# A change to a kernel

A Trainium2 kernel in raw Bass. Each change is traced through the code before it is run; then its result is given, and at the end why.

## The inputs

From the reference program:

~~~python
kernel_name = 'mk_decoder_postln_d4_seqx_r4_945b3a'
~~~

The reference program's inputs, by name, type and shape:

~~~text
x: float32 [16, 128, 256]
ctx_1024: float32 [16, 128, 256]
L0_attn_qkv_w: float32 [256, 768]
L0_attn_qkv_b: float32 [768]
L0_attn_out_w: float32 [256, 256]
L0_attn_out_b: float32 [256]
L0_attn_proj: float32 [16, 16, 64]
L0_xattn_Wq: float32 [256, 256]
L0_xattn_Wk: float32 [256, 256]
L0_xattn_Wv: float32 [256, 256]
L0_ffn_ln1_w: float32 [256]
L0_ffn_ln1_b: float32 [256]
L0_ffn_in_proj_w: float32 [768, 256]
L0_ffn_in_proj_b: float32 [768]
L0_ffn_out_proj_w: float32 [256, 256]
L0_ffn_out_proj_b: float32 [256]
L0_ffn_ln2_w: float32 [256]
L0_ffn_ln2_b: float32 [256]
L0_ffn_router_w: float32 [8, 256]
L0_ffn_w1: float32 [8, 256, 512]
L0_ffn_w2: float32 [8, 512, 256]
L1_attn_norm_w: float32 [256]
L1_attn_Wq: float32 [256, 256]
L1_attn_Wk: float32 [256, 128]
L1_attn_Wv: float32 [256, 128]
L1_attn_Wo: float32 [256, 256]
L1_attn_gate: float32 []
L1_attn_log_temperature: float32 []
L1_xattn_w: float32 [1, 1, 256]
L1_xattn_u: float32 [1, 1, 256]
L1_ffn_wr: float32 [256]
L1_ffn_br: float32 []
L1_ffn_W1: float32 [8, 256, 1024]
L1_ffn_b1: float32 [8, 1024]
L1_ffn_W2: float32 [8, 1024, 256]
L1_ffn_b2: float32 [8, 256]
L2_attn_qkv_w: float32 [256, 768]
L2_attn_c1: float32 []
L2_attn_c2: float32 []
L2_attn_conv1_w: float32 [4, 1, 3]
L2_attn_gn_g: float32 [4]
L2_attn_gn_b: float32 [4]
L2_attn_conv2_w: float32 [1, 4, 3]
L2_attn_conv2_b: float32 [1]
L2_attn_ch_w1: float32 [256, 64]
L2_attn_ch_b1: float32 [64]
L2_attn_ch_w2: float32 [64, 256]
L2_attn_ch_b2: float32 [256]
L2_attn_proj_w: float32 [256, 256]
L2_attn_proj_b: float32 [256]
L2_xattn_Wq: float32 [256, 256]
L2_xattn_bq: float32 [256]
L2_xattn_Wk: float32 [256, 256]
L2_xattn_bk: float32 [256]
L2_xattn_Wv: float32 [256, 256]
L2_xattn_bv: float32 [256]
L2_xattn_Wo: float32 [256, 256]
L2_xattn_bo: float32 [256]
L2_ffn_router_w: float32 [8, 256]
L2_ffn_router_bias: float32 [8]
L2_ffn_sw1: float32 [256, 512]
L2_ffn_sw3: float32 [256, 512]
L2_ffn_sw2: float32 [512, 256]
L2_ffn_ew1: float32 [8, 256, 256]
L2_ffn_ew2: float32 [8, 256, 256]
L3_attn_in_proj_w: float32 [1024, 256]
L3_attn_conv_w: float32 [512, 1, 4]
L3_attn_conv_b: float32 [512]
L3_attn_x_proj_w: float32 [544, 512]
L3_attn_dt_proj_w: float32 [512, 512]
L3_attn_dt_proj_b: float32 [512]
L3_attn_A_log: float32 [512, 16]
L3_attn_D: float32 [512]
L3_attn_out_proj_w: float32 [256, 512]
L3_ffn_k0: bool [512, 1024]
L3_ffn_k1: bool [1024, 1024]
L3_ffn_k2: bool [1024, 256]
L3_ffn_s0: float32 []
L3_ffn_s1: float32 []
L3_ffn_s2: float32 []
~~~

## The kernel

This version passes the check below. Parts that the changes do not touch are left out, as marked.

~~~python
from contextlib import ExitStack
import concourse.bass as bass
from concourse import mybir
F32 = mybir.dt.float32
BF16 = mybir.dt.bfloat16
I32 = mybir.dt.int32
U8 = mybir.dt.uint8
ALU = mybir.AluOpType
ACT = mybir.ActivationFunctionType
AX_X = mybir.AxisListType.X
P = 128
NB = 4
D = 256
FT = D // P
T = NB * P
NH, DH = 16, 16
SLOT = 32
SHIFT_ROW = 16
EPS = 1e-5
BIG = float(2.0 ** 100)
EXPERTS = 8
SEQUENCES = 16
PAIR_DONE = [2, 2, 4, 4]
class Chain:
    def __init__(self, eng, sem):
        self.eng, self.sem, self.n = eng, sem, 0
# ... lines 27 to 34 left out
class Net:
    def __init__(self, nc, cx, params, cols, consts):
        self.nc, self.cx, self.params, self.cols = nc, cx, params, cols
        def sb(name, shape, dt=F32):
            return cx.enter_context(nc.sbuf_tensor(name, shape, dt))
        self.x = sb("x_tokens", [P, NB, D])
        self.xT = sb("x_features", [P, FT, T])
        self.ctx = sb("ctx_tokens", [P, NB, D])
        self.ctxT = sb("ctx_features", [P, FT, T])
        self.r = sb("residual_sum", [P, NB, D])
        self.stats = sb("ln_stats", [P, NB, 6])
        self.mv = sb("ln_mean_var", [P, NB, 2])
        self.var = sb("ln_var_eps", [P, NB])
        self.rvar = sb("ln_inverse_var", [P, NB])
        self.rstd = sb("ln_rstd", [P, NB])
        self.spare = sb("table_load_output", [P, 8])
        self.table_loads = 0
        self.turn_next = False
        self.ident = sb("identity", [P, P])
        self.identb = sb("identity_bf16", [P, P], BF16)
        self.mates_qk = sb("mates_bias_qk", [P, 4, P], BF16)
        self.mates_kq = sb("mates_bias_kq", [P, 4, P], BF16)
        self.keep_kq = sb("causal_keep_kq", [P, P])
        self.causal_qk = sb("causal_bias_qk", [P, 4, P], BF16)
        self.causal_kq = sb("causal_bias_kq", [P, 4, P], BF16)
# ... lines 60 to 69 stand in the diff
        return lambda name, shape, dt=F32: sub.enter_context(
            self.nc.sbuf_tensor(f"{self.stage}_{name}", shape, dt))
    def signals(self, n):
        assert n <= len(self.pool)
        return self.pool[:n]
# ... lines 75 to 77 left out
    def weights(self, sub):
        self.stage = sub
        at, out = 0, {}
        for name, n in self.cols[sub]:
            out[name] = self.w_room[SUBLAYERS.index(sub) % 2][:, at:at + n]
            at += n
        return out
def tiles(ap, k):
    return ap.rearrange("p (k n) -> p k n", k=k)
def seq(b):
    return slice(b * P, (b + 1) * P)
def transposes(pe, net, src, banks, done, src_ready=None):
    for b in range(NB):
        if src_ready is not None:
            pe.wait_ge(src_ready, b + 1)
        for f in range(FT):
            mm = pe.transpose(net.banks[banks[f]][:, seq(b)], src[:, b, f * P:(f + 1) * P], net.ident[:])
            if b == NB - 1:
                mm.then_inc(done, 1)
def project(pe, out, w, src, m, start=True, stop=True):
    k = w.shape[1]
    for f in range(k):
        mm = pe.matmul(out, w[:, f, m * P:(m + 1) * P], src[:, f, :], start=start and f == 0,
                       stop=stop and f == k - 1)
    return mm
def project_tokens(pe, out, srcT, b, w, start=True, stop=True):
    k = w.shape[1]
    for f in range(k):
        mm = pe.matmul(out, srcT[:, f, seq(b)], w[:, f, :], start=start and f == 0,
# ... lines 107 to 110 left out
class Finish:
    def __init__(self, net, signals, banks=(0, 1)):
        self.net, self.banks = net, banks
        self.var_ready, self.rstd_ready, self.x_ready, self.xT_in_psum = signals
    def run_dve(self, dve, chain, add):
        net, nc = self.net, self.net.nc
        for b in range(NB):
            chain(add(b))
            chain.step(nc.vector.bn_stats(net.stats[:, b, :], net.r[:, b, :]))
        chain.settle()
        aggregate_dve(net, chain)
        nc.vector.reciprocal(net.rvar[:], net.var[:]).then_inc(self.var_ready, 1)
        dve.wait_ge(self.rstd_ready, 1)
        for b in range(NB):
            nc.vector.tensor_scalar(net.x[:, b, :], net.r[:, b, :], net.mv[:, b, 0:1],
                                    net.rstd[:, b:b + 1], ALU.subtract, ALU.mult).then_inc(self.x_ready, 1)
        if net.turn_next:
            dve.wait_ge(self.xT_in_psum, 2)
            nc.vector.tensor_copy(net.xT[:, 1, :], net.banks[self.banks[1]][:])
    def run_act(self, act):
        net, nc = self.net, self.net.nc
        load_table(net, ACT.Sqrt)
        act.wait_ge(self.var_ready, 1)
        nc.scalar.activation(net.rstd[:], net.rvar[:], ACT.Sqrt).then_inc(self.rstd_ready, 1)
        if net.turn_next:
            act.wait_ge(self.xT_in_psum, 1)
            nc.scalar.copy(net.xT[:, 0, :], net.banks[self.banks[0]][:])
    def run_pe(self, pe):
        net = self.net
        if net.turn_next:
            transposes(pe, net, net.x, self.banks, self.xT_in_psum, self.x_ready)
def load_table(net, func):
    net.table_loads += 1
    at = net.table_loads % 8
    net.nc.scalar.activation(net.spare[:, at:at + 1], net.ident[:, 0:1], func)
def aggregate_dve(net, chain):
    nc = net.nc
    for b in range(NB):
        chain.step(nc.vector.bn_aggr(net.mv[:, b, :], net.stats[:, b, :]))
# ... lines 150 to 279 stand in the diff
    wqk, wv, wo = tiles(w["wqk"], FT), tiles(w["wv"], FT), tiles(w["wo"], FT)
    proj = tiles(w["proj"], 8)
    with ExitStack() as sub:
        sb = net.scratch(sub)
        qk = sb("qk", [P, 4, T])
        prime = net.e_room[:, 0:16 * T].rearrange("p (t m n) -> p t m n", t=2, m=8)
        scores = [sb(f"scores{i}", [P, 2, 8, P]) for i in range(2)]
        den = sb("denominator", [P, NH])
        context = sb("context", [P, NB, D])
        contextT = sb("contextT", [P, FT, T])
# ... lines 290 to 296 stand in the diff
            @block.sync
            def _(sp):
                prefetch(sp)
            @block.tensor
            def _(pe):
                pe.wait_ge(net.ready["l0_attn"], 16)
                for m in range(4):
                    project(pe, net.banks[2 + m][:], wqk, net.xT, m).then_inc(qk_in_psum, 1)
                for b in range(NB):
                    project_tokens(pe, half(net, (6, 7), b), net.xT, b, wv).then_inc(v_in_psum, 1)
# ... lines 307 to 315 left out
                pe.wait_ge(v_ready, NB)
                def score(b):
                    for u in range(2):
                        n = 2 * b + u
                        if n >= 2:
                            pe.wait_ge(scores_ready, 2 * (n - 1))
                        for i in range(4):
                            for j in range(2):
                                rows = slice(64 * j, 64 * j + 64)
                                mm = pe.matmul(net.banks[2 * (n % 2) + j][:, seq(i)],
                                               prime[rows, 1, 4 * u + i, seq(b)],
                                               prime[rows, 0, 4 * u + i, seq(b)], start=True, stop=True,
                                               tile_position=(64 * j, 0))
                                if i == 3:
# ... lines 330 to 346 stand in the diff
                for b in range(NB):
                    project_tokens(pe, net.banks[Y[b]][:, 0:D], contextT, b, wo).then_inc(y_ready, 1)
                finish.run_pe(pe)
            @block.scalar
            def _(act):
                act.wait_ge(net.ready["l0_attn"], 16)
                for m in range(4):
                    act.wait_ge(qk_in_psum, m + 1)
                    nc.scalar.activation(qk[:, m, :], net.banks[2 + m][:], ACT.Identity,
                                         bias=w["bqk"][:, m:m + 1]).then_inc(qk_ready, 1)
                for pair in range(8):
# ... lines 358 to 363 stand in the diff
            @block.vector
            def _(dve):
                chain = Chain(dve, dve_steps)
                dve.wait_ge(net.ready["l0_attn"], 16)
                for b in range(NB):
                    dve.wait_ge(v_in_psum, PAIR_DONE[b])
                    nc.vector.tensor_tensor(net.v1[:, b, :, 0:DH],
                                            half(net, (6, 7), b).rearrange("p (h d) -> p h d", h=NH),
                                            w["bv"].rearrange("p (h d) -> p h d", h=NH),
                                            ALU.add).then_inc(v_ready, 1)
                for pair in range(8):
                    dve.wait_ge(prime_in_psum, 2 * pair + 2)
                    nc.vector.tensor_scalar(prime[:, 1, pair, :], net.banks[2 + (2 * pair + 1) % 4][:], 0.0,
# ... lines 377 to 383 stand in the diff
                            pairs = slice(4 * (n % 2), 4 * (n % 2) + 4)
                            nc.vector.tensor_tensor(scores[b % 2][:, j, pairs, :],
                                                    net.banks[2 * (n % 2) + j][:].rearrange(
                                                        "p (h q) -> p h q", h=4),
                                                    net.keep_kq[:].unsqueeze(1).broadcast_to([P, 4, P]),
# ... lines 389 to 406 stand in the diff
                def add(b):
                    dve.wait_ge(y_ready, b + 1)
                    return nc.vector.tensor_tensor(net.r[:, b, :], xb[:, b, :], net.banks[Y[b]][:, 0:D],
                                                   ALU.add)
                finish.run_dve(dve, chain, add)
            @block.gpsimd
            def _(pool):
                pool.wait_ge(net.ready["l0_attn"], 16)
                nc.gpsimd.tensor_tensor(xb[:], net.x[:], w["bo"].unsqueeze(1).broadcast_to([P, NB, D]),
                                        ALU.add).then_inc(xb_ready, 1)
    net.end_sublayer()
def l0_xattn(net, prefetch):
    nc = net.nc
# ... lines 420 to 429 stand in the diff
                prefetch(sp)
            @block.tensor
            def _(pe):
                pe.wait_ge(net.ready["l0_xattn"], 16)
                for m in range(4):
                    project(pe, net.banks[2 + m][:], wk, net.ctxT, m).then_inc(qk_in_psum, 1)
                for b in range(NB):
                    project_tokens(pe, half(net, (6, 7), b), net.ctxT, b, wv).then_inc(v_in_psum, 1)
                for m in range(4):
                    pe.wait_ge(k_ready, m + 1)
                    project(pe, net.banks[2 + m][:], wq, net.xT, m).then_inc(qk_in_psum, 1)
                pe.wait_ge(q_ready, 4)
                pe.wait_ge(v_ready, NB)
                heads.run_pe(pe)
                finish.run_pe(pe)
            @block.scalar
            def _(act):
                act.wait_ge(net.ready["l0_xattn"], 16)
                load_table(net, ACT.Exp)
                for m in range(4):
                    act.wait_ge(qk_in_psum, m + 1)
                    nc.scalar.activation(heads.kT[:, m, :], net.banks[2 + m][:], ACT.Relu,
                                         bias=w["one_rows"][:, 0:1]).then_inc(k_ready, 1)
                for m in range(4):
                    act.wait_ge(qk_in_psum, m + 5)
                    nc.scalar.activation(heads.qT[:, m, :], net.banks[2 + m][:],
                                         ACT.Relu).then_inc(q_ready, 1)
                heads.run_act(act)
                finish.run_act(act)
            @block.vector
            def _(dve):
                chain = Chain(dve, dve_steps)
                for b in range(NB):
                    dve.wait_ge(v_in_psum, PAIR_DONE[b])
                    nc.vector.tensor_scalar(net.v1[:, b, :, 0:DH],
                                            half(net, (6, 7), b).rearrange("p (h d) -> p h d", h=NH),
                                            0.0, None, ALU.max).then_inc(v_ready, 1)
                heads.run_dve(dve, chain)
                def add(b):
                    dve.wait_ge(heads.context_ready, b + 1)
                    return nc.vector.tensor_tensor(net.r[:, b, :], net.x[:, b, :],
                                                   heads.context[:, b, :], ALU.add)
                finish.run_dve(dve, chain, add)
# ... lines 473 to 509 stand in the diff
            def _(sp):
                prefetch(sp)
            @block.tensor
            def _(pe):
                pe.wait_ge(net.ready["l0_ffn_attention"], 16)
                transposes(pe, net, normed, (0, 1), hT_in_psum, h_ready)
                pe.wait_ge(hT0_ready, 1)
                pe.wait_ge(hT1_ready, 1)
                for m in range(4):
                    project(pe, net.banks[2 + m][:], wk, net.xT, m).then_inc(qk_in_psum, 1)
                for b in range(NB):
                    project_tokens(pe, half(net, (6, 7), b), net.xT, b, wv).then_inc(v_in_psum, 1)
                for m in range(4):
                    pe.wait_ge(k_ready, m + 1)
                    project(pe, net.banks[2 + m][:], wq, net.xT, m).then_inc(qk_in_psum, 1)
                pe.wait_ge(q_ready, 4)
                pe.wait_ge(v_ready, NB)
                heads.run_pe(pe)
                back.run_pe(pe)
                transposes(pe, net, normed, (0, 1), h2T_in_psum, h2_ready)
            @block.scalar
            def _(act):
# ... lines 532 to 535 left out
                load_table(net, ACT.Exp)
                act.wait_ge(hT_in_psum, 1)
                nc.scalar.activation(net.xT[:, 0, :], net.banks[0][:], ACT.Identity,
                                     scale=w["ln1_w"][:, 0:1],
# ... lines 540 to 554 left out
                nc.scalar.activation(net.xT[:, 0, :], net.banks[0][:], ACT.Identity,
                                     scale=w["ln2_w"][:, 0:1],
# ... lines 557 to 603 left out
class Experts:
    HIDDEN, OUT = (1, 2, 3), ((4, 5), (6, 7))
    def __init__(self, net, sub, name, signals, n_hidden, func, bias=None, slots=EXPERTS):
        self.net, self.n, self.func, self.bias, self.slots = net, n_hidden, func, bias, slots
        (self.hidden_in_psum, self.hidden_ready, self.out_in_psum, self.out_taken) = signals
        self.hidden = [net.scratch(sub)(f"hidden{i}", [P, n_hidden, T])
                       for i in range(2)]
        loop = next(part for part in LOOPS if name in part)
        self.loads = 16 * (1 + [s for s in loop if s in RUN and s in EXPERT_NETS].index(name))
    def w1(self, e):
        at = (e % self.slots) * self.n * 2 * D
        return tiles(self.net.e_room[:, at:at + self.n * D], FT)
    def w2(self, e):
        at = (e % self.slots) * self.n * 2 * D + self.n * D
        return tiles(self.net.e_room[:, at:at + self.n * D], self.n)
    def run_pe(self, pe, before_out=None):
        net = self.net
# ... lines 621 to 642 left out
    def run_act(self, act):
        for e in range(EXPERTS):
            if e >= 2:
                act.wait_ge(self.out_in_psum, NB * (e - 1))
            for m in range(self.n):
                n = e * self.n + m
                act.wait_ge(self.hidden_in_psum, n + 1)
                kw = {"bias": self.bias[:, n:n + 1]} if self.bias is not None else {}
                self.net.nc.scalar.activation(self.hidden[e % 2][:, m, :],
                                              self.net.banks[self.HIDDEN[n % 3]][:], self.func,
                                              **kw).then_inc(self.hidden_ready, 1)
    def run_dve(self, dve, gates, base):
        net = self.net
# ... lines 656 to 688 left out
def l0_ffn_experts(net, prefetch):
# ... lines 690 to 692 left out
    with ExitStack() as sub:
        sb = net.scratch(sub)
        logits_in_psum, shifted_ready, exp_ready, dve_steps = net.signals(12)[8:]
        finish = Finish(net, net.signals(8)[4:])
        experts = Experts(net, sub, "l0_ffn_experts", net.signals(4), 4, ACT.Gelu)
        mx, total = sb("logit_max", [P, NB]), sb("exp_sum", [P, NB])
# ... lines 699 to 701 left out
        with nc.Block() as block:
# ... lines 703 to 706 left out
            def _(pe):
                pe.wait_ge(net.ready["l0_ffn_experts"], 16)
                for b in range(NB):
                    mm = project_tokens(pe, logits[:, b, :], net.xT, b, router)
# ... lines 711 to 736 left out
Q_HEADS, KV_HEADS, HD = 4, 2, 64
def l1_attn(net, prefetch):
    nc = net.nc
    w = net.weights("l1_attn")
    wq, wkv, wo = (tiles(w[n], FT) for n in ("wq", "wkv", "wo"))
    with ExitStack() as sub:
        sb = net.scratch(sub)
        normed = sb("normed", [P, NB, D])
# ... lines 745 to 750 left out
        mx = sb("score_max", [P, NB, 2, 2])
        negT = sb("negmaxT", [P, P])
        probs = sb("probs", [P, 2, NB, 2, P])
        rec = sb("inverse_sum", [P, NB, Q_HEADS])
        context = sb("context", [P, NB, D])
        contextT = sb("contextT", [P, FT, T])
# ... lines 757 to 761 left out
        finish = Finish(net, net.signals(4))
        HT, QKV, UNIT_T, SCORES, NEG_T = (0, 1), (2, 3, 4, 5), (6, 7, 0), ((2, 3), (4, 5)), 1
        SHIFTED, SUMS, CT, Y = ((6, 7), (2, 3)), (4, 5, 0, 1), (6, 7), (2, 3, 4, 5)
# ... lines 765 to 940 left out
        sb = net.scratch(sub)
# ... lines 942 to 951 left out
        finish = Finish(net, net.signals(4))
# ... lines 953 to 1050 left out
        sb = net.scratch(sub)
        dve_steps = net.signals(9)[8]
        finish = Finish(net, net.signals(8)[4:])
# ... lines 1054 to 1104 left out
def l2_attn(net, prefetch):
    nc = net.nc
    w = net.weights("l2_attn")
    wqk, wv, wo, ch_w1 = (tiles(w[n], FT) for n in ("wqk", "wv", "wo", "ch_w1"))
    c1, c2, conv2_b = w["c1"], w["c2"], w["conv2_b"]
    ROWS = slice(0, CT_)
    with ExitStack() as sub:
        sb = net.scratch(sub)
# ... lines 1113 to 1134 left out
        finish = Finish(net, net.signals(4))
        QK, V, SMALL, CHANNEL, Y = (2, 3, 4, 5), (6, 7), 0, 1, (2, 3, 4, 5)
        small, channel = net.banks[SMALL], net.banks[CHANNEL]
        with nc.Block() as block:
# ... lines 1139 to 1142 left out
            def _(pe):
# ... lines 1144 to 1149 left out
                for f in range(FT):
                    mm = pe.matmul(channel[0:64, 0:NB], ch_w1[:, f, :], mean[:, f, :],
# ... lines 1152 to 1154 left out
                for f in range(FT):
                    mm = pe.matmul(channel[:, f * NB:(f + 1) * NB], w["ch_w2"][0:64, f * P:(f + 1) * P],
# ... lines 1157 to 1201 left out
            def _(dve):
# ... lines 1203 to 1265 left out
                tt(one["scale"][:], one["group_var"][:], w["gn_g"][ROWS, :], ALU.mult).then_inc(scale_ready, 1)
# ... lines 1267 to 1275 left out
                dve.wait_ge(exp_ready, 1)
# ... lines 1277 to 1280 left out
                dve.wait_ge(xb_ready, 1)
                def add(b):
                    dve.wait_ge(y_ready, b + 1)
# ... lines 1284 to 1287 left out
            def _(pool):
# ... lines 1289 to 1291 left out
                nc.gpsimd.tensor_tensor(xb[:], net.x[:], w["bo"].unsqueeze(1).broadcast_to([P, NB, D]),
                                        ALU.add).then_inc(xb_ready, 1)
    net.end_sublayer()
def l2_xattn(net, prefetch):
    nc = net.nc
# ... lines 1297 to 1307 stand in the diff
            def _(sp):
                prefetch(sp)
            @block.tensor
            def _(pe):
                pe.wait_ge(net.ready["l2_xattn"], 16)
                for m in range(4):
                    project(pe, net.banks[2 + m][:], wk, net.ctxT, m).then_inc(qk_in_psum, 1)
                for b in range(NB):
                    project_tokens(pe, half(net, (6, 7), b), net.ctxT, b, wv).then_inc(v_in_psum, 1)
                for m in range(4):
                    pe.wait_ge(k_ready, m + 1)
                    project(pe, net.banks[2 + m][:], wq, net.xT, m).then_inc(qk_in_psum, 1)
                pe.wait_ge(q_ready, 4)
                pe.wait_ge(v_ready, NB)
                heads.run_pe(pe)
                back.run_pe(pe)
                finish.run_pe(pe)
            @block.scalar
            def _(act):
                load_table(net, ACT.Exp)
                act.wait_ge(net.ready["l2_xattn"], 16)
                for m in range(4):
                    act.wait_ge(qk_in_psum, m + 1)
                    nc.scalar.activation(heads.kT[:, m, :], net.banks[2 + m][:], ACT.Identity,
                                         bias=w["bk"][:, m:m + 1]).then_inc(k_ready, 1)
                for m in range(4):
                    act.wait_ge(qk_in_psum, m + 5)
                    nc.scalar.activation(heads.qT[:, m, :], net.banks[2 + m][:], ACT.Identity,
                                         bias=w["bq"][:, m:m + 1]).then_inc(q_ready, 1)
                heads.run_act(act)
# ... lines 1338 to 1362 left out
def l2_ffn(net, prefetch):
# ... lines 1364 to 1366 left out
    with ExitStack() as sub:
        sb = net.scratch(sub)
        (logits_in_psum, sigmoid_ready, gate_in_psum, silu_ready, up_in_psum, swiglu_ready,
         shared_in_psum, shared_taken, dve_steps) = net.signals(17)[8:]
        finish = Finish(net, net.signals(8)[4:])
# ... lines 1372 to 1378 left out
        with nc.Block() as block:
# ... lines 1380 to 1383 left out
            def _(pe):
                pe.wait_ge(net.ready["l2_ffn"], 16)
                for b in range(NB):
                    mm = project_tokens(pe, logits[:, b, :], net.xT, b, router)
# ... lines 1388 to 1438 left out
DI, STATES, TAPS = 512, 16, 4
DT_ = DI // P
def l3_attn(net, prefetch):
# ... lines 1442 to 1445 left out
    with ExitStack() as sub:
        sb = net.scratch(sub)
# ... lines 1448 to 1457 left out
        room = net.e_room
        padded = room[:, 0:DT_ * NB * (P + 3)].rearrange("p (m b t) -> p m b t", m=DT_, b=NB)
        at = DT_ * NB * (P + 3)
# ... lines 1461 to 1465 left out
        Y = (4, 5, 6, 7)
# ... lines 1467 to 1471 left out
        finish = Finish(net, net.signals(4), banks=(2, 3))
        with nc.Block() as block:
# ... lines 1474 to 1477 left out
            def _(pe):
# ... lines 1479 to 1487 left out
                for k in range(DT_):
                    mm = pe.matmul(net.banks[6][0:2 * STATES, :], w_x[:, k, DI:DI + 2 * STATES], u[:, k, :],
# ... lines 1490 to 1497 left out
                def add_up(s):
                    pe.wait_ge(out_ready, s + 1)
                    for m in range(DT_):
                        mm = pe.matmul(net.banks[m][:], net.ident[:], out[s % 2][:, m, :],
# ... lines 1502 to 1641 left out
def l3_xattn(net, prefetch):
    nc = net.nc
    net.stage = "l3_xattn"
    with ExitStack() as sub:
        kv = net.scratch(sub)("kv", [P, NB, FT, D])
        kv_in_psum, kv_ready, y_ready, dve_steps = net.signals(8)[4:]
        finish = Finish(net, net.signals(4))
        with nc.Block() as block:
# ... lines 1650 to 1653 left out
            def _(pe):
                for b in range(NB):
                    for m in range(FT):
                        mm = pe.matmul(net.banks[2 + b][:, m * D:(m + 1) * D], net.ctx[:, b, m * P:(m + 1) * P],
# ... lines 1658 to 1679 left out
BITS = 4 * 1024 + 8 * 1024 + 8 * D
BITS_AT = (2 * 1024 + 8 * 1024 + 8 * D)
def load_bits(net, sp):
    room = net.e_room[:, BITS_AT:BITS_AT + BITS // 4].bitcast(I32)
    sp.dma_start(room, net.params["l3_ffn_bits"]).then_inc(net.expert_ready[0], 16)
def l3_ffn(net, prefetch):
    nc = net.nc
    w = net.weights("l3_ffn")
    with ExitStack() as sub:
        sb = net.scratch(sub)
        scale = sb("scales", [P, 2])
        h0, h1 = sb("hidden0", [P, 8, T]), sb("hidden1", [P, 8, T])
        room = net.e_room
# ... lines 1693 to 1699 left out
        finish = Finish(net, net.signals(4))
        loads = 16 * (1 + sum(s in EXPERT_NETS for s in LAST_LOOP if s in RUN))
        with nc.Block() as block:
# ... lines 1703 to 1723 left out
            def _(act):
                act.wait_ge(scale_ready, 1)
                for m in range(8):
                    act.wait_ge(h0_in_psum, m + 1)
                    nc.scalar.activation(h0[:, m, :], net.banks[2 + m % 4][:], ACT.Relu,
                                         scale=scale[:, 0:1]).then_inc(h0_ready, 1)
                for m in range(8):
                    act.wait_ge(h1_in_psum, m + 1)
                    nc.scalar.activation(h1[:, m, :], net.banks[2 + m % 4][:], ACT.Relu,
                                         scale=scale[:, 1:2]).then_inc(h1_ready, 1)
# ... lines 1734 to 1756 left out
EXPERT_COLS = {"l0_ffn_experts": 2048, "l1_ffn": 4096, "l2_ffn": 1024}
# ... lines 1758 to 1776 left out
SUBLAYERS = ["l0_attn", "l0_xattn", "l0_ffn_attention", "l0_ffn_experts", "l1_attn", "l1_xattn", "l1_ffn",
# ... lines 1778 to 1784 left out
def decoder(nc, x, ctx, out, params, cols, consts):
    with ExitStack() as cx:
        net = Net(nc, cx, params, cols, consts)
        io_done = cx.enter_context(nc.semaphore("io_done"))
        constants_ready = cx.enter_context(nc.semaphore("constants_ready"))
        ctxT_in_psum = cx.enter_context(nc.semaphore("ctxT_in_psum"))
        xT_in_psum = cx.enter_context(nc.semaphore("xT_in_psum"))
        net.ready = {s: cx.enter_context(nc.semaphore(f"{s}_weights_ready")) for s in SUBLAYERS}
        net.expert_ready = [cx.enter_context(nc.semaphore(f"expert{e}_weights_ready"))
                            for e in range(EXPERTS)]
        net.out_stored = cx.enter_context(nc.semaphore("out_stored"))
        between = [nc.dram_tensor(f"stream{i}", x.shape, F32).ap() for i in range(2)]
        def load_weights(sp, sub):
# ... lines 1798 to 1800 left out
            room = net.w_room[SUBLAYERS.index(sub) % 2]
            sp.dma_start(room[:, 0:n], params[sub]).then_inc(net.ready[sub], 16)
        with nc.Block() as block:
            @block.sync
            def _(sp):
                for name, dst in (("ident", net.ident), ("identb", net.identb),
                                  ("mates_qk", net.mates_qk), ("mates_kq", net.mates_kq),
# ... lines 1808 to 1810 left out
                    sp.dma_start(dst[:].rearrange("p a k -> p (a k)") if len(dst.shape) == 3 else dst[:],
                                 consts[name]).then_inc(constants_ready, 16)
                sp.wait_ge(constants_ready, 16 * 9)
            @block.gpsimd
# ... lines 1815 to 1821 stand in the diff
            dst = out if k == len(loops) - 1 else between[k]
            group_loop(net, names, src, dst, ctx, load_weights, io_done, ctxT_in_psum, xT_in_psum)
def group_loop(net, names, src, dst, ctx, load_weights, io_done, ctxT_in_psum, xT_in_psum):
    nc = net.nc
    across = names[0] in ACROSS
    ctx_g = ctx.rearrange("(g b) t d -> g t b d", b=NB)
# ... lines 1828 to 1833 left out
    with nc.Fori(0, GROUPS) as g:
        with nc.Block() as block:
            @block.sync
            def _(sp):
                if not across:
                    sp.dma_start(net.ctx[:], ctx_g[g]).then_inc(io_done, 16)
# ... lines 1840 to 1846 left out
            def _(pe):
                pe.wait_ge(io_done, 16 * (NB + (not across)))
                if not across:
                    transposes(pe, net, net.ctx, (0, 1), ctxT_in_psum)
# ... lines 1851 to 1901 left out
def parameters(i):
    import numpy as np
    proj = np.zeros((8, P, P), np.float32)
    for h in range(NH):
        at = (h % 8) * DH
# ... lines 1907 to 1973 left out
def kernel(**inputs):
# ... lines 1975 to 1996 left out
    consts = {n: dram(n, a) for n, a in {
        "ident": np.eye(P, dtype=np.float32), "identb": np.eye(P).astype(ml_dtypes.bfloat16),
        "mates_qk": np.tile(below.T, 4).astype(ml_dtypes.bfloat16),
        "mates_kq": np.tile(below, 4).astype(ml_dtypes.bfloat16),
# ... lines 2001 to 2003 left out
        "before": np.tile(np.tril(np.ones((EXPERTS, EXPERTS), np.float32), -1).reshape(1, -1), (P, 1)),
        "keep_kq": (key <= query).astype(np.float32)}.items()}
    x, ctx = dram("x", inputs["x"]), dram("ctx", inputs["ctx_1024"])
# ... lines 2007 to 2010 left out
~~~

## The check

Each version is built for the chip and then run in the instruction-level simulator with its race detector on. The run must end, and the outputs must be finite and agree with the reference within bounds. A version can fail by a data race, a semaphore race, a deadlock, NaN or inf, wrong values, a read of memory that it has not written, or a refusal by the build. The simulator fills memory that was never written with NaN and refuses most reads of bytes that still belong to an earlier tile.

## Change 1, to the kernel above

~~~diff
--- before.py
+++ after.py
@@ -60,10 +60,11 @@
         self.inside = sb("inside_places", [P, NB * (P + 2)])
         self.before = sb("earlier_expert", [P, EXPERTS * EXPERTS])
         self.negmax = [sb(f"negmax_slots{i}", [P, NH, SLOT]) for i in range(2)]
-        self.v1 = sb("values_and_one", [P, NB, NH, DH + 1])
+        self.v1 = sb("values_and_one", [P, NB, NH, SLOT])
         self.w_room = [sb(f"weights{i}", [P, max(cols["room"])]) for i in range(2)]
         self.e_room = sb("expert_weights", [P, cols["expert_room"]])
-        self.banks = [cx.enter_context(nc.psum_tensor(f"bank{i}", [P, 512], F32)) for i in range(8)]
+        self.psum = cx.enter_context(nc.psum_tensor("bank", [P, 8, 512], F32))
+        self.banks = [self.psum[:, i, :] for i in range(8)]
         self.pool = [cx.enter_context(nc.semaphore(f"signal{i}")) for i in range(40)]
         self.consts = consts
     def scratch(self, sub):
@@ -150,130 +151,109 @@
     chain.settle()
     chain(nc.vector.tensor_scalar(net.var[:], net.mv[:, :, 1], EPS, None, ALU.add))
 class Heads16:
-    SCORES, SHIFTED, MAXT, CONTEXT = (0, 1), (2, 3), 4, (5, 6)
     def __init__(self, net, sub, signals, masked, scale):
         self.net, self.masked, self.scale = net, masked, scale
-        (self.scores_ready, self.max_ready, self.negmax_ready, self.negmaxT_ready,
-         self.shift_ready, self.shifted_ready, self.exp_ready, self.sums_ready,
-         self.context_ready) = signals
-        nc = net.nc
+        (self.scores_ready, self.negmax_ready, self.negmaxT_ready, self.shift_ready, self.shifted_ready,
+         self.exp_ready, self.contextT_ready, self.copy_ready, self.sums_ready, self.context_ready) = signals
         sb = net.scratch(sub)
         self.qT = sb("q_slots", [P, 4, T])
         self.kT = sb("k_slots", [P, 4, T])
         self.probs = [sb(f"probs{i}", [P, 4, 4, P]) for i in range(2)]
-        self.mx = [sb(f"score_max{i}", [P, 4, 4]) for i in range(2)]
+        self.contextT = [tiles(net.r[:, 2 * i:2 * i + 2, :].rearrange("p b d -> p (b d)"), 4) for i in range(2)]
         self.rec = [sb(f"inverse_sum{i}", [P, NH]) for i in range(2)]
         self.context = sb("context", [P, NB, D])
+        self.scores, self.shifted = net.psum[:, 0:4, :], net.psum[:, 4:8, :]
+        self.maxT, self.ctxT, self.ctx = net.banks[0], net.banks[4], net.banks[1]
+    def sixteen_heads(self, pe, out, lhs, rhs, b, mask):
+        if self.masked:
+            for r in range(4):
+                pe.matmul(out[:, r, :], self.net.identb[:], mask[:].rearrange("p a k -> p (a k)"),
+                          start=True, stop=True)
+        for t in range(4):
+            for r in range(4):
+                at = SLOT * r
+                mm = pe.matmul(out[:, r, seq(t)], lhs[at:at + SLOT, t, seq(b)],
+                               rhs[at:at + SLOT, t, seq(b)], start=not self.masked, stop=True,
+                               skip_group_check=True, tile_position=(at, 0))
+        return mm
     def run_pe(self, pe):
         net = self.net
-        def four_tiles(out_banks, lhs, rhs, b, u, mask, done):
-            if self.masked:
-                for s in range(2):
-                    pe.matmul(net.banks[out_banks[s]][:], net.identb[:],
-                              mask[:].rearrange("p a k -> p (a k)"), start=True, stop=True)
-            for t in range(4):
-                for s in range(2):
-                    at = SLOT * (2 * u + s)
-                    mm = pe.matmul(net.banks[out_banks[s]][:, seq(t)], lhs[at:at + SLOT, t, seq(b)],
-                                   rhs[at:at + SLOT, t, seq(b)], start=not self.masked, stop=True,
-                                   skip_group_check=True, tile_position=(at, 0))
-                    if t == 3:
-                        mm.then_inc(done, 1)
-        def scores(b, u):
-            n = 2 * b + u
-            if n:
-                pe.wait_ge(self.max_ready, 2 * n)
-            four_tiles(self.SCORES, self.qT, self.kT, b, u, net.mates_qk, self.scores_ready)
-        def negmax_transposes(b):
-            pe.wait_ge(self.negmax_ready, b + 1)
-            if b:
-                pe.wait_ge(self.shift_ready, b)
-            for t in range(4):
-                mm = pe.transpose(net.banks[self.MAXT][:, seq(t)],
-                                  net.negmax[b % 2][:, 4 * t:4 * t + 4, :].rearrange("p h s -> p (h s)"),
-                                  net.ident[:])
-            mm.then_inc(self.negmaxT_ready, 1)
-        def shifted(b, u):
-            n = 2 * b + u
-            pe.wait_ge(self.shift_ready, b + 1)
-            if n:
-                pe.wait_ge(self.exp_ready, 2 * n)
-            four_tiles(self.SHIFTED, self.kT, self.qT, b, u, net.mates_kq, self.shifted_ready)
-        def context(b):
-            pe.wait_ge(self.exp_ready, 4 * (b + 1))
+        for k in range(NB + 2):
+            if k < NB:
+                if k >= 1:
+                    pe.wait_ge(self.shift_ready, k)
+                if k >= 3:
+                    pe.wait_ge(self.context_ready, k - 2)
+                self.sixteen_heads(pe, self.scores, self.qT, self.kT, k,
+                                   net.mates_qk).then_inc(self.scores_ready, 1)
+            if 1 <= k <= NB:
+                pe.wait_ge(self.shift_ready, k)
+                if k >= 2:
+                    pe.wait_ge(self.exp_ready, k - 1)
+                    pe.wait_ge(self.copy_ready, k - 1)
+                self.sixteen_heads(pe, self.shifted, self.kT, self.qT, k - 1,
+                                   net.mates_kq).then_inc(self.shifted_ready, 1)
+            if k < NB:
+                pe.wait_ge(self.negmax_ready, k + 1)
+                for t in range(4):
+                    mm = pe.transpose(self.maxT[:, seq(t)],
+                                      net.negmax[k % 2][:, 4 * t:4 * t + 4, :].rearrange("p h s -> p (h s)"),
+                                      net.ident[:])
+                mm.then_inc(self.negmaxT_ready, 1)
+            if k >= 2:
+                pe.wait_ge(self.copy_ready, k - 1)
+                if k >= 3:
+                    pe.wait_ge(self.context_ready, k - 2)
+                for t in range(4):
+                    mm = pe.transpose(self.ctx[:, seq(t)], self.contextT[k % 2][:, t, :], net.ident[:])
+                mm.then_inc(self.sums_ready, 1)
+            if 1 <= k <= NB:
+                pe.wait_ge(self.exp_ready, k)
+                for t in range(4):
+                    for r in range(4):
+                        at = SLOT * r
+                        mm = pe.matmul(self.ctxT[at:at + SLOT, seq(t)], net.v1[:, k - 1, 4 * t + r, :],
+                                       self.probs[(k - 1) % 2][:, r, t, :], start=True, stop=True,
+                                       skip_group_check=True, tile_position=(0, at))
+                mm.then_inc(self.contextT_ready, 1)
+    def run_act(self, act):
+        nc = self.net.nc
+        for b in range(NB):
+            act.wait_ge(self.shifted_ready, b + 1)
             if b >= 2:
-                pe.wait_ge(self.context_ready, b - 1)
-            for h in range(NH):
-                mm = pe.matmul(net.banks[self.CONTEXT[b % 2]][:, h * (DH + 1):(h + 1) * (DH + 1)],
-                               self.probs[b % 2][:, h % 4, h // 4, :], net.v1[:, b, h, :], start=True, stop=True)
-            mm.then_inc(self.sums_ready, 1)
-        scores(0, 0)
-        scores(0, 1)
-        for b in range(NB):
-            if b + 1 < NB:
-                scores(b + 1, 0)
-            negmax_transposes(b)
-            shifted(b, 0)
-            if b + 1 < NB:
-                scores(b + 1, 1)
-            shifted(b, 1)
-            if b:
-                context(b - 1)
-        context(NB - 1)
-    def run_act(self, act):
-        for b in range(NB):
-            for s in range(4):
-                act.wait_ge(self.shifted_ready, 4 * b + s + 1)
-                if b >= 2 and s == 0:
-                    act.wait_ge(self.sums_ready, b - 1)
-                self.net.nc.scalar.activation(
-                    self.probs[b % 2][:, s, :, :].rearrange("p t q -> p (t q)"),
-                    self.net.banks[self.SHIFTED[s % 2]][:], ACT.Exp,
-                    scale=self.scale).then_inc(self.exp_ready, 1)
+                act.wait_ge(self.contextT_ready, b - 1)
+            nc.scalar.activation(self.probs[b % 2][:].rearrange("p r t q -> p r (t q)"), self.shifted,
+                                 ACT.Exp, scale=self.scale).then_inc(self.exp_ready, 1)
+            act.wait_ge(self.contextT_ready, b + 1)
+            if b >= 2:
+                act.wait_ge(self.sums_ready, b - 1)
+            nc.scalar.copy(self.contextT[b % 2][:].rearrange("p t q -> p (t q)"),
+                           self.ctxT).then_inc(self.copy_ready, 1)
     def run_dve(self, dve, chain):
         net, nc = self.net, self.net.nc
-        def maxima(b, u):
-            if u == 0 and b >= 2:
-                dve.wait_ge(self.negmax_ready, b - 1)
-            for s in (2 * u, 2 * u + 1):
-                dve.wait_ge(self.scores_ready, 4 * b + s + 1)
-                nc.vector.reduce_max(self.mx[b % 2][:, :, s],
-                                     net.banks[self.SCORES[s % 2]][:].rearrange("p (t k) -> p t k", t=4),
-                                     AX_X).then_inc(self.max_ready, 1)
-        def negate(b):
-            dve.wait_ge(self.max_ready, 4 * (b + 1))
-            if b >= 2:
-                dve.wait_ge(self.negmaxT_ready, b - 1)
-            nc.vector.tensor_scalar(net.negmax[b % 2][:, :, SHIFT_ROW],
-                                    self.mx[b % 2][:].rearrange("p t s -> p (t s)"), -1.0, None,
-                                    ALU.mult).then_inc(self.negmax_ready, 1)
+        def maxima(b):
+            dve.wait_ge(self.scores_ready, b + 1)
+            nc.vector.reduce_max(net.negmax[b % 2][:, :, SHIFT_ROW].rearrange("p (t r) -> p r t", t=4),
+                                 self.scores.rearrange("p r (t k) -> p r t k", t=4), AX_X,
+                                 negate=True).then_inc(self.negmax_ready, 1)
         def shift(b):
             dve.wait_ge(self.negmaxT_ready, b + 1)
-            dve.wait_ge(self.scores_ready, 4 * (b + 1))
             nc.vector.tensor_tensor(self.qT[:, :, seq(b)], self.qT[:, :, seq(b)],
-                                    net.banks[self.MAXT][:].rearrange("p (t q) -> p t q", t=4),
+                                    self.maxT.rearrange("p (t q) -> p t q", t=4),
                                     ALU.add).then_inc(self.shift_ready, 1)
         def normalise(b):
             dve.wait_ge(self.sums_ready, b + 1)
-            got = net.banks[self.CONTEXT[b % 2]][:, 0:NH * (DH + 1)].rearrange("p (h d) -> p h d", h=NH)
+            got = self.ctx.rearrange("p (h s) -> p h s", s=SLOT)
             chain(nc.vector.reciprocal(self.rec[b % 2][:], got[:, :, DH]))
-            nc.vector.tensor_tensor(self.context[:, b, :].rearrange("p (h d) -> p h d", h=NH),
-                                    got[:, :, 0:DH],
+            nc.vector.tensor_tensor(self.context[:, b, :].rearrange("p (h d) -> p h d", h=NH), got[:, :, 0:DH],
                                     self.rec[b % 2][:].unsqueeze(2).broadcast_to([P, NH, DH]),
                                     ALU.mult).then_inc(self.context_ready, 1)
-        maxima(0, 0)
-        maxima(0, 1)
-        negate(0)
-        for b in range(NB):
-            if b + 1 < NB:
-                maxima(b + 1, 0)
-            shift(b)
-            if b + 1 < NB:
-                maxima(b + 1, 1)
-                negate(b + 1)
-            if b:
-                normalise(b - 1)
-        normalise(NB - 1)
+        for k in range(NB + 2):
+            if k < NB:
+                maxima(k)
+                shift(k)
+            if k >= 2:
+                normalise(k - 2)
 def l0_attn(net, prefetch):
     nc = net.nc
     w = net.weights("l0_attn")
@@ -290,7 +270,9 @@
         xb = sb("x_plus_bias", [P, NB, D])
         (qk_in_psum, qk_ready, v_in_psum, v_ready, prime_in_psum,
          qprime_ready, kprime_ready, scores_in_psum, scores_ready, sums_ready, context_ready,
-         cT_in_psum, cT0_ready, cT1_ready, y_ready, xb_ready, dve_steps) = net.signals(21)[4:]
+         cT_in_psum, cT0_ready, cT1_ready, y_ready, xb_ready, dve_steps, contextT_in_psum,
+         copied) = net.signals(23)[4:]
+        slots_sb = [tiles(net.r[:, 2 * i:2 * i + 2, :].rearrange("p b d -> p (b d)"), 4) for i in range(2)]
         finish = Finish(net, net.signals(4))
         Y = (4, 5, 6, 7)
         with nc.Block() as block:
@@ -330,17 +312,29 @@
                                     mm.then_inc(scores_in_psum, 1)
                 def context_of(b):
                     pe.wait_ge(scores_ready, 4 * (b + 1))
+                    if b:
+                        pe.wait_ge(copied, b)
+                    for t in range(4):
+                        for r in range(4):
+                            h, at = 4 * t + r, SLOT * r
+                            mm = pe.matmul(net.banks[6][at:at + SLOT, seq(t)], net.v1[:, b, h, :],
+                                           scores[b % 2][:, h % 2, h // 2, :], start=True, stop=True,
+                                           skip_group_check=True, tile_position=(0, at))
+                    mm.then_inc(contextT_in_psum, 1)
+                def turn(b):
+                    pe.wait_ge(copied, b + 1)
+                    if b:
+                        pe.wait_ge(context_ready, b)
+                    for t in range(4):
+                        mm = pe.transpose(net.banks[7][:, seq(t)], slots_sb[b % 2][:, t, :], net.ident[:])
+                    mm.then_inc(sums_ready, 1)
+                for b in range(NB + 2):
+                    if b < NB:
+                        score(b)
+                    if 1 <= b <= NB:
+                        context_of(b - 1)
                     if b >= 2:
-                        pe.wait_ge(context_ready, b - 1)
-                    for h in range(NH):
-                        mm = pe.matmul(net.banks[6 + b % 2][:, h * (DH + 1):(h + 1) * (DH + 1)],
-                                       scores[b % 2][:, h % 2, h // 2, :], net.v1[:, b, h, :], start=True, stop=True)
-                    mm.then_inc(sums_ready, 1)
-                for b in range(NB):
-                    score(b)
-                    if b:
-                        context_of(b - 1)
-                context_of(NB - 1)
+                        turn(b - 2)
                 transposes(pe, net, context, (2, 3), cT_in_psum, context_ready)
                 pe.wait_ge(cT0_ready, 1)
                 pe.wait_ge(cT1_ready, 1)
@@ -358,6 +352,12 @@
                     act.wait_ge(prime_in_psum, 2 * pair + 1)
                     nc.scalar.activation(prime[:, 0, pair, :], net.banks[2 + (2 * pair) % 4][:],
                                          ACT.Relu).then_inc(qprime_ready, 1)
+                for b in range(NB):
+                    act.wait_ge(contextT_in_psum, b + 1)
+                    if b >= 2:
+                        act.wait_ge(sums_ready, b - 1)
+                    nc.scalar.copy(slots_sb[b % 2][:].rearrange("p t q -> p (t q)"),
+                                   net.banks[6][:]).then_inc(copied, 1)
                 act.wait_ge(cT_in_psum, 1)
                 nc.scalar.copy(contextT[:, 0, :], net.banks[2][:]).then_inc(cT0_ready, 1)
                 finish.run_act(act)
@@ -377,7 +377,7 @@
                                             None, ALU.max).then_inc(kprime_ready, 1)
                 def mask(b):
                     if b >= 2:
-                        dve.wait_ge(sums_ready, b - 1)
+                        dve.wait_ge(contextT_in_psum, b - 1)
                     for n in (2 * b, 2 * b + 1):
                         for j in range(2):
                             dve.wait_ge(scores_in_psum, 2 * n + j + 1)
@@ -389,18 +389,18 @@
                                                     ALU.mult).then_inc(scores_ready, 1)
                 def divide(b):
                     dve.wait_ge(sums_ready, b + 1)
-                    got = net.banks[6 + b % 2][:, 0:NH * (DH + 1)].rearrange("p (h d) -> p h d", h=NH)
+                    got = net.banks[7][:].rearrange("p (h s) -> p h s", s=SLOT)
                     chain(nc.vector.tensor_scalar(den[:], got[:, :, DH], 1e-6, None, ALU.add))
                     chain(nc.vector.reciprocal(den[:], den[:]))
                     nc.vector.tensor_tensor(context[:, b, :].rearrange("p (h d) -> p h d", h=NH),
                                             got[:, :, 0:DH], den[:].unsqueeze(2).broadcast_to([P, NH, DH]),
                                             ALU.mult).then_inc(context_ready, 1)
                     dve.wait_ge(context_ready, b + 1)
-                for b in range(NB):
-                    mask(b)
-                    if b:
-                        divide(b - 1)
-                divide(NB - 1)
+                for b in range(NB + 2):
+                    if b < NB:
+                        mask(b)
+                    if b >= 2:
+                        divide(b - 2)
                 dve.wait_ge(cT_in_psum, 2)
                 nc.vector.tensor_copy(contextT[:, 1, :], net.banks[3][:]).then_inc(cT1_ready, 1)
                 dve.wait_ge(xb_ready, 1)
@@ -420,10 +420,10 @@
     w = net.weights("l0_xattn")
     wq, wk, wv = (tiles(w[n], FT) for n in ("wq", "wk", "wv"))
     with ExitStack() as sub:
-        sig = net.signals(19)
-        qk_in_psum, q_ready, k_ready, v_in_psum, v_ready, dve_steps = sig[13:]
-        finish = Finish(net, sig[9:13])
-        heads = Heads16(net, sub, sig[:9], masked=False, scale=DH ** -0.5)
+        sig = net.signals(20)
+        qk_in_psum, q_ready, k_ready, v_in_psum, v_ready, dve_steps = sig[14:]
+        finish = Finish(net, sig[10:14])
+        heads = Heads16(net, sub, sig[:10], masked=False, scale=DH ** -0.5)
         with nc.Block() as block:
             @block.sync
             def _(sp):
@@ -473,37 +473,38 @@
     net.end_sublayer()
 class OutputProjection:
     Y = (2, 3, 4, 7)
-    def __init__(self, net, sub, heads, wo, signals):
+    def __init__(self, net, heads, wo, signals, room):
         self.net, self.heads, self.wo = net, heads, wo
         self.cT_in_psum, self.cT0_ready, self.cT1_ready, self.y_ready = signals
-        self.contextT = net.scratch(sub)("contextT", [P, FT, T])
+        self.contextT = room
     def y(self, b):
         return self.net.banks[self.Y[b]][:, 0:D]
     def run_pe(self, pe):
-        transposes(pe, self.net, self.heads.context, (0, 1), self.cT_in_psum, self.heads.context_ready)
+        transposes(pe, self.net, self.heads.context, (5, 6), self.cT_in_psum, self.heads.context_ready)
         pe.wait_ge(self.cT0_ready, 1)
         pe.wait_ge(self.cT1_ready, 1)
         for b in range(NB):
             project_tokens(pe, self.y(b), self.contextT, b, self.wo).then_inc(self.y_ready, 1)
     def run_act(self, act):
         act.wait_ge(self.cT_in_psum, 1)
-        self.net.nc.scalar.copy(self.contextT[:, 0, :], self.net.banks[0][:]).then_inc(self.cT0_ready, 1)
+        self.net.nc.scalar.copy(self.contextT[:, 0, :], self.net.banks[5][:]).then_inc(self.cT0_ready, 1)
     def run_dve(self, dve):
         dve.wait_ge(self.cT_in_psum, 2)
         self.net.nc.vector.tensor_copy(self.contextT[:, 1, :],
-                                       self.net.banks[1][:]).then_inc(self.cT1_ready, 1)
+                                       self.net.banks[6][:]).then_inc(self.cT1_ready, 1)
 def l0_ffn_attention(net, prefetch):
     nc = net.nc
     w = net.weights("l0_ffn_attention")
     wq, wk, wv, wo = (tiles(w[n], FT) for n in ("wq", "wk", "wv", "wo"))
     with ExitStack() as sub:
-        sig = net.signals(39)
+        sig = net.signals(40)
         (h_ready, hT_in_psum, hT0_ready, hT1_ready, qk_in_psum, q_ready, k_ready, v_in_psum, v_ready,
          xb_ready, x1_ready, base_ready, h2_ready, h2T_in_psum, h2T_ready, var_ready, rstd_ready,
-         dve_steps) = sig[13:31]
-        heads = Heads16(net, sub, sig[:9], masked=True, scale=DH ** -0.5)
-        back = OutputProjection(net, sub, heads, wo, sig[9:13])
+         dve_steps) = sig[14:32]
+        heads = Heads16(net, sub, sig[:10], masked=True, scale=DH ** -0.5)
         normed = net.scratch(sub)("normed", [P, NB, D])
+        back = OutputProjection(net, heads, wo, sig[10:14],
+                                tiles(normed[:].rearrange("p b d -> p (b d)"), FT))
         xb = net.scratch(sub)("x_plus_bias", [P, NB, D])
         with nc.Block() as block:
             @block.sync
@@ -1297,11 +1298,11 @@
     w = net.weights("l2_xattn")
     wq, wk, wv, wo = (tiles(w[n], FT) for n in ("wq", "wk", "wv", "wo"))
     with ExitStack() as sub:
-        sig = net.signals(24)
-        qk_in_psum, q_ready, k_ready, v_in_psum, v_ready, xb_ready, dve_steps = sig[17:]
-        finish = Finish(net, sig[13:17])
-        heads = Heads16(net, sub, sig[:9], masked=False, scale=DH ** -0.5)
-        back = OutputProjection(net, sub, heads, wo, sig[9:13])
+        sig = net.signals(25)
+        qk_in_psum, q_ready, k_ready, v_in_psum, v_ready, xb_ready, dve_steps = sig[18:]
+        finish = Finish(net, sig[14:18])
+        heads = Heads16(net, sub, sig[:10], masked=False, scale=DH ** -0.5)
+        back = OutputProjection(net, heads, wo, sig[10:14], net.scratch(sub)("contextT", [P, FT, T]))
         xb = net.scratch(sub)("x_plus_bias", [P, NB, D])
         with nc.Block() as block:
             @block.sync
@@ -1815,7 +1816,9 @@
             def _(pool):
                 for buf in net.negmax:
                     nc.gpsimd.memset(buf[:], 0.0)
-                nc.gpsimd.memset(net.v1[:], 1.0)
+                nc.gpsimd.memset(net.v1[:], 0.0)
+                nc.gpsimd.drain()
+                nc.gpsimd.memset(net.v1[:, :, :, DH], 1.0)
         loops = [names for names in ([n for n in part if n in RUN] for part in LOOPS) if names]
         for k, names in enumerate(loops):
             src = x if k == 0 else between[k - 1]
~~~

### Trace

1. Hunks in order.
 - `Net`: `v1` becomes `[P, NB, NH, SLOT]`; one PSUM tensor `[P, 8, 512]` replaces eight, with `banks` as views.
 - `Heads16`: scores in banks 0-3, shifted in 4-7, `maxT` in 0, `ctxT` in 4, `ctx` in 1; `contextT` lives in `net.r`; ten signals.
 - `l0_attn`: `contextT_in_psum`, `copied`, `slots_sb` in `net.r`; bank 6 transposed context, bank 7 turned back.
 - `l0_xattn`, `l2_xattn`, `l0_ffn_attention`: signal slices.
 - `OutputProjection`: banks 5, 6; `contextT` is passed in, aliasing `normed` in one stage.
 - Pool: `v1` zeroed, drained, column `DH` set to 1.

2. Signal counts. `Heads16` unpacks 10 names from `sig[:10]`. `l0_xattn`: 10 + 4 + 6 = 20. `l2_xattn`: 10 + 4 + 4 + 7 = 25. `l0_attn`: `signals(23)[4:]` gives 19, and the list has 17 old plus 2 new. `l0_ffn_attention`: `sig[14:32]` is 18 for 18 names; 40 meets `assert n <= len(self.pool)` with a pool of 40. Whether a left-out line indexes `sig[32:]` or `sig[31:]` is not shown. The printed unpackings close.

3. Who writes `v1`? Pool writes 0 everywhere, `nc.gpsimd.drain()`, then 1 in column 16; both memsets touch the same partitions on the same cores. The sublayers write only `0:DH`. Columns 17-31 are 0 and column 16 is 1, so all 32 stationary columns are finite. Left-out readers of `v1`, if any, cannot be checked.

4. Layout in `Heads16`. Head h = 4t+r: score in bank r, columns `seq(t)`. The reduce reads `[P, r, t, k]` across four banks and writes `negmax[..., SHIFT_ROW]` as `"p (t r) -> p r t"`, shape `[P,4,4]`, so head 4t+r gets its own maximum; three free input dimensions and two output ones. Transposing chunk t puts head 4t+r, slot 16 on partition 32r+16, where `qT` keeps it. The exp writes `probs[:, r, t, :]` from bank 4+r. The context matmul writes partitions 32r..32r+31, columns `seq(t)`. The transpose back gives column 128t+32r+s = 32h+s, which `"p (h s) -> p h s"` reads. Correct.

5. Can row tiles collide in PSUM? `sixteen_heads` has row tile `at = 32r` writing only bank r of `out`, so concurrent row tiles go to different banks. The context matmuls in bank 4 are column tiles, `(0, at)`, on disjoint quadrants, each K = 128. The Trainium skill's PSUM page permits different column tiles in one bank and gives `has_written` per quadrant; each of these matmuls starts and accumulates nothing. In the masked case the full-array mask matmul starts each bank first and sets all bits; later `start=False` matmuls add. Clean.

6. `Heads16`, k = 0. PE writes banks 0-3, `scores_ready` 1. DVE `maxima(0)` gives `negmax_ready` 1. PE waits for 1 and transposes into bank 0, which DVE has finished reading; `negmaxT_ready` 1. DVE `shift(0)` then rewrites `qT` block 0, which the score matmuls have finished reading; `shift_ready` 1.
 k = 1: PE waits `shift_ready` 1, writes 0-3, then 4-7 (`shifted_ready` 1), waits `negmax_ready` 2, transposes, waits `exp_ready` 1, writes bank 4 after exp has left it; `contextT_ready` 1. ACT copies to `contextT[0]`, `copy_ready` 1.

7. k = 2. Scores(2) needs `shift_ready` 2; bank 1 has not held `ctx` yet. Shifted(1) waits `exp_ready` 1 and `copy_ready` 1, so bank 4 is free. After `negmax_ready` 3, bank 1's scores are read and `ctx` may use it; at the same time DVE reads bank 0 in `shift(2)`, another bank. `sums_ready` 1. Then the context of block 1. `maxima(2)` rewrites `negmax[0]` after DVE waited `negmaxT_ready` 1.
 k = 3: scores(3) overwrite bank 1. Has `normalise(0)` finished? PE waits `context_ready, k - 2` = 1. Closed. ACT copy(2) into `contextT[0]` waits `sums_ready` 1.

8. Last trips and deadlock. k = 4: shifted(3) needs `shift_ready` 4, `exp_ready` 3, `copy_ready` 3; `ctx` needs `copy_ready` 3 and `context_ready` 2, and DVE reaches `normalise(1)` at its k = 3 with `sums_ready` 2 from PE's k = 3. k = 5: `copy_ready` 4 follows `contextT_ready` 4 from k = 4; `context_ready` 3 comes from DVE's k = 4. ACT's exp(3) needs `contextT_ready` 2. No cycle. `rec[0]` reuse by `normalise(2)` waits `sums_ready` 3, issued after PE saw `context_ready` 2; the RAW on `rec` goes through `chain`.

9. `net.r` as scratch. `add(0)` in `l0_xattn` writes `net.r[:, 0, :]` after `normalise(3)`, which waited `sums_ready` 4, meaning every transpose read of `contextT` is complete. ACT's writes precede those through `copy_ready`. In `l0_attn`, `divide(3)` waits `sums_ready` 4 likewise. Closed. Uses of `net.r` in left-out parts of `l0_ffn_attention` are not shown.

10. `l0_attn` loop. b = 0 and 1: scores, then `context_of(0)` after `scores_ready` 4; bank 6 held V, and PE waited `v_ready` NB. b = 2: score n = 4 needs `scores_ready` 6, n = 5 needs 8, both from `mask(0)`/`mask(1)`, which wait on no context. `mask(2)` waits `contextT_in_psum` 1, given at b = 1. `turn(0)` waits `copied` 1. b = 3: n = 7 needs 12, `mask(2)` complete; then `turn(1)` waits `context_ready` 1 from `divide(0)`. `mask(3)` needs `contextT_in_psum` 2, given at b = 2. ACT copy(2) needs `sums_ready` 1. b = 5: `turn(3)` waits `copied` 4. Y banks 6 and 7 are then free: `copied` 4 and, through the transposes' wait, `context_ready` 4. `den` reuse waits `context_ready, b + 1`. Closed.

11. `OutputProjection`. Would `transposes` into (5, 6) meet exp(3)? PE waited `exp_ready` 4 before the last context matmul. Y bank 4 was copied (`copy_ready` 4 at k = 5); banks 2, 3 were reduced; bank 7 was exped. Bank 1, read by `normalise(3)`, is not touched. ACT reads bank 5 and DVE bank 6.

12. `normed` alias. The first transposes of `normed` complete before `cT_in_psum`, as TensorE matmuls finish in order. Its shape folds to `[P, 2, 512]`. The second normalisation must follow `y_ready` 4; those DVE lines are left out. Other reads of `normed` are not shown.

13. Operands and space. The exp takes 2048 PSUM elements, within ScalarE's 4K; the PSUM page of the Trainium skill bars two PSUM tensor inputs for VectorE, and each new DVE op has one. `v1` grows 64 x 15 x 4 = 3840 B per partition; `contextT` leaves `l0_ffn_attention` (4096 B) and the `mx` pair leaves too. The other stages' total cannot be formed.

14. Weighing: no printed access is unordered and no wait is unmet. The riskiest new access is `ctx` sharing bank 1 with scores, closed by `pe.wait_ge(self.context_ready, k - 2)` at k >= 3. Residual risk lies in left-out users of `v1`, `sig` and `normed`, and in space. The forecast is a pass.

Verdict before the run: it passes the check (chance of passing: 82 in 100).

### Result

The version passed the check. It also gave the right result on a Trainium2 chip.

## Why change 1 passed

A near version failed with a data race:

~~~text
PsumBankConflict: PSUM bank conflict (core 0): DVE READ(bank) and the earlier PE WRITE(bank) both use PSUM bank 1, partitions 0-31, and nothing orders them: the earlier instruction is PE instruction #2150 and engine DVE is only synchronized with PE instructions through #2144.
Prior Instruction I-1529 :  PE Matmult out=[dt.float32@bank_set+768:[[4096, 128], [1, 128]]] in=[dt.float32@identity_set:[[128, 128], [1, 128]], dt.float32@l0_ffn_attention_context_set+640:[[1024, 128], [1, 128]]] start_tensor_calc=True stop_tensor_calc=True is_transpose=True tile_size=(128, 128) tile_position=(0, 0) 
[cut]
~~~

From that version to this one:

~~~diff
--- before.py
+++ after.py
@@ -481,5 +481,5 @@
         return self.net.banks[self.Y[b]][:, 0:D]
     def run_pe(self, pe):
-        transposes(pe, self.net, self.heads.context, (0, 1), self.cT_in_psum, self.heads.context_ready)
+        transposes(pe, self.net, self.heads.context, (5, 6), self.cT_in_psum, self.heads.context_ready)
         pe.wait_ge(self.cT0_ready, 1)
         pe.wait_ge(self.cT1_ready, 1)
@@ -488,9 +488,9 @@
     def run_act(self, act):
         act.wait_ge(self.cT_in_psum, 1)
-        self.net.nc.scalar.copy(self.contextT[:, 0, :], self.net.banks[0][:]).then_inc(self.cT0_ready, 1)
+        self.net.nc.scalar.copy(self.contextT[:, 0, :], self.net.banks[5][:]).then_inc(self.cT0_ready, 1)
     def run_dve(self, dve):
         dve.wait_ge(self.cT_in_psum, 2)
         self.net.nc.vector.tensor_copy(self.contextT[:, 1, :],
-                                       self.net.banks[1][:]).then_inc(self.cT1_ready, 1)
+                                       self.net.banks[6][:]).then_inc(self.cT1_ready, 1)
 def l0_ffn_attention(net, prefetch):
     nc = net.nc
~~~

The easiest place to break is the hand-over from `Heads16.run_pe` to `OutputProjection.run_pe`. At k = 5 PE turns block 3 into `self.ctx`, bank 1, and `normalise(3)` then reads that bank. Meanwhile `transposes` starts on block b as soon as `context_ready` reaches b + 1, so blocks 0 to 2 wait only for 3, which `normalise(2)` gives. Nothing makes them wait for `normalise(3)`.

The near version sent these transposes to `(0, 1)`. The message names a PE write at `bank_set+768`, which is bank 1, columns 256 on (512 + 256), reading `context_set+640`, which is block 2, second feature half (2 x 256 + 128). The unordered DVE read is likely `normalise(3)`. The message says DVE is synchronized only through #2144, and the write is #2150. Six transposes serve blocks 0 to 2, which fits #2144 being the last one behind `sums_ready` 4.

The passing version writes `(5, 6)`, and ACT and DVE copy from 5 and 6. Those banks were last read by `exp(3)`, and PE passed `pe.wait_ge(self.exp_ready, k)` with k = 4 before the last context matmuls. The deciding rule, from the message and the PSUM page of the Trainium skill, is that two engines must be ordered per bank and quadrant.

The trace in hindsight. The forecast was right. Step 11 decided it: it placed `transposes` in 5 and 6, ordered `exp(3)` by `exp_ready` 4, and noted that bank 1, "read by `normalise(3)`", is not touched. Step 14 ranked a different access, the reuse of bank 1 by scores, as the riskiest; that place is closed too, but the near run broke at the hand-over. Steps 2, 3, 9, 12 and 13 left doubts in left-out lines: other slices of `sig`, users of `v1`, `net.r` and `normed`, and the space total. The pass in the simulator shows that none of these stops the check, and the chip run also gave the right result.

To carry over. When a change moves a helper's outputs to other PSUM banks, check the stage that follows on the same engine: a per-block wait frees only the blocks it counts, so a bank still read for the last block must not be a target of the next stage's first writes unless they are ordered after that read.
